# A change to a kernel

A Trainium2 kernel in raw Bass for eight cores. Each change is traced through the code before it is run; then its result is given, and at the end why.

## The inputs

From the reference program:

~~~python
kernel_name = 'mk_xattn_seq_d2_seqx_r2_369d7a'
~~~

The reference program's inputs, by name, type and shape, before any split over the cores:

~~~text
x: float32 [32, 256, 512]
ctx_512: float32 [32, 256, 256]
fside_BxSxS_0: float32 [32, 256, 256]
L0_xattn_a_ln1_g: float32 [512]
L0_xattn_a_ln1_b: float32 [512]
L0_xattn_a_ln2_g: float32 [256]
L0_xattn_a_ln2_b: float32 [256]
L0_xattn_a_Wq: float32 [512, 512]
L0_xattn_a_bq: float32 [512]
L0_xattn_a_Wk: float32 [256, 512]
L0_xattn_a_bk: float32 [512]
L0_xattn_a_Wv: float32 [256, 512]
L0_xattn_a_bv: float32 [512]
L0_xattn_a_Wo: float32 [512, 512]
L0_xattn_a_bo: float32 [512]
L0_xattn_v_ln1_g: float32 [512]
L0_xattn_v_ln1_b: float32 [512]
L0_xattn_v_ln2_g: float32 [256]
L0_xattn_v_ln2_b: float32 [256]
L0_xattn_v_Wq: float32 [512, 512]
L0_xattn_v_bq: float32 [512]
L0_xattn_v_Wk: float32 [256, 512]
L0_xattn_v_bk: float32 [512]
L0_xattn_v_Wv: float32 [256, 512]
L0_xattn_v_bv: float32 [512]
L0_xattn_v_Wo: float32 [512, 512]
L0_xattn_v_bo: float32 [512]
L0_xattn_ln_g: float32 [512]
L0_xattn_ln_b: float32 [512]
L0_xattn_fc_W: float32 [512, 512]
L0_xattn_fc_b: float32 [512]
L1_xattn_Wq: float32 [512, 512]
L1_xattn_bq: float32 [512]
L1_xattn_Wk: float32 [256, 512]
L1_xattn_bk: float32 [512]
L1_xattn_Wv: float32 [256, 512]
L1_xattn_bv: float32 [512]
L1_xattn_Wo: float32 [512, 512]
L1_xattn_bo: float32 [512]
~~~

## The kernel

This version passes the check below. Parts that the changes do not touch are left out, as marked.

~~~python
from contextlib import ExitStack
import concourse.bass as bass
from concourse import mybir
F32 = mybir.dt.float32
F32R = mybir.dt.float32r
ALU = mybir.AluOpType
ACT = mybir.ActivationFunctionType
AX = mybir.AxisListType
P = 128
EPS = 1e-5
HI, LO = 0, 1
N_CORES = 8
VECTORS = [(f"{k}_{name}", width) for k in ("a", "v")
           for name, width in (("g1", 512), ("b1", 512), ("g2", 256), ("b2", 256), ("bq", 512), ("bk", 512), ("bv", 512))]
VECTORS += [("1_bq", 512), ("1_bk", 512), ("1_bv", 512), ("ln_g", 512), ("ln_b", 512)]
ROWS = (("attn", 0, 2), ("fc", 32, 1), ("1", 64, 1))
KEY_WIDTH = 256 + 1
QK_WIDTH, QK_STRIDE, VO_WIDTH = 512 + 256, 512 + 256 + 8, 256 + 512
def build_kernel(nc, x, ctx, ctxT, fside, vectors, key_rows, rows, weights, fc_W, out):
    B, L, D = x.shape
    K, C = ctx.shape[1:]
    E = weights["a"]["qk"].shape[1] * P
    NT, NK, ND, NC, NE = L // P, K // P, D // P, C // P, E // P
    SCALE = float(E) ** -0.5
    ATT = ("a", "v", "1")
# ... lines 26 to 31 left out
    with ExitStack() as stack:
        def sb(name, shape, dt=F32, on=stack):
            return on.enter_context(nc.sbuf_tensor("t_" + name, shape, dt))
        def sem(name):
            return stack.enter_context(nc.semaphore(name))
        M = {k: sb(f"M_{k}", [P, 2, ND, C], F32R) for k in ATT}
# ... lines 38 to 46 left out
        banks = [stack.enter_context(nc.psum_tensor(f"bank{j}", [P, 512], F32)) for j in range(8)]
# ... lines 48 to 57 left out
        NS = 3 * 2
# ... lines 59 to 84 left out
        def pair(name, k):
            return sb(f"{name}_{k}", [P, 2, 2, 256], F32R)
# ... lines 87 to 97 left out
        cT |= {k: pair("cT", k) for k in "av"}
        A0, A1, A2, F0, F1, F2, N0, N1 = banks
        names = """
            x_loaded ctx_loaded fside_loaded ctx1_loaded ctxT1_loaded out0_stored out1_stored
# ... lines 102 to 118 left out
        names += """
            columns_loaded key_row_loaded bias_rows_loaded fc_loaded ident_ready ones_ready
            key_row_spread key_scale_ready key_bias_ready bk_ready G_done G_taken H_done M_high M_split O_high O_split
            m_raw_step m_step m_done m_shift_ready m_copied qk_step drift_ready level_ready
            u_step u_done u_copied row_scaled row_step row_done row_copied fc_high fc_split fc_row_step
        """.split()
        s = {n: sem(n) for n in names}
        def column(name, j=None):
            at, width = vector_at[name]
            return cols[:, at:at + width] if j is None else cols[:, at + j:at + j + 1]
        PIECES = {("qk", "a"): [(0, 1), (1, 2), (2, 3), (3, 4)]}
        def pieces(w, k):
            return PIECES.get((w, k), [(0, 2), (2, 4)])
        def loaded(engine, w, k, chunks=range(NE)):
            slot, uses = {"a": (0, 1), "v": (1, 1), "1": (0, 2)}[k]
            for j, (first, end) in enumerate(pieces(w, k)):
                if first <= chunks[-1] and chunks[0] < end:
                    engine.wait_ge(s[f"{w}_slot{slot}_{j}_loaded"], 16 * uses)
        def WqT(n, e):
            return raw_qk[n % 2][:, e, 0:D]
        def WkT(n, e, width=C):
            return raw_qk[n % 2][:, e, D:D + width]
        def WvT(n, e):
            return raw_vo[n % 2][:, e, 0:C]
        def Wo(n, e):
            return raw_vo[n % 2][:, e, C:VO_WIDTH]
        G_bank, H_bank = [[A0, A1, A2, F0], [A0, A1, A2, F0], [F0, F1]], [[F1, F2], [F1, F2], [F2, F0]]
        u_bank, small_bank, small_at = N0, [A1, A1, F1], [0, 4, 0]
        row_bank, fc_row_bank = {"v": N0, "1": F0}, N1
        def G_of(n, j):
            return G_bank[n][j][:, 0:C] if n < 2 else G_bank[n][j // 2][:, (j % 2) * C:(j % 2 + 1) * C]
        x_rows = x.rearrange("b (t p) d -> b p t d", p=P)
        ctx_rows = ctx.rearrange("b (t p) d -> b p t d", p=P)
        ctxT_rows = ctxT.rearrange("b (t p) d -> b p t d", p=P)
        fside_rows = fside.rearrange("b (t p) d -> b p t d", p=P)
        out_rows = out.rearrange("b (t p) d -> b p t d", p=P)
        SUM_STEPS = ND
        ROW_ADDS = [[(0, 0, 3), (1, 1, 4), (2, 2, 5), (3, 3, 6)], [(0, 4, 9), (1, 5, 10), (2, 6, 11), (3, 7, 12)],
                    [(1, 8, 14), (2, 9, 15), (3, 10, 16)]]
        ROW_STEP_OF = {number: step for adds in ROW_ADDS for _, number, step in adds}
        ROW_KEYS = [(1, 2), (7, 8)]
        ROW_DONE = {"v": 13, "1": 17}
        def row_slot(number):
            return [row_term[:, 0, :], row_term[:, 1, :], rows_of(ctx1_in), rows_of(ctxT1_in)][number % 4]
        ITERATIONS = [(0, "NTAW"), (1, "NTAF"), (2, "NTAFZ"), (3, "AFZ")]
        LAST = B - 1
        assert B == len(ITERATIONS)
        WARM_UP = 9
        def row_tile(t):
            return t * P, P
        def in_tile(tile, half, span):
            return tile[:, half, :, span[0]:span[0] + span[1]]
        def in_bank(bank, span, chunks=2):
            return bank[:, 0:chunks * span[1]].rearrange("p (c l) -> p c l", c=chunks)
        def layer_rows(f):
            return x_in if f == LAST else y
        def layer_keys(f):
            return (kT["v"], rows_split["a"], cT["a"]) if f == LAST else (kT["1"], rows_split["1"], cT["1"])
        def halves(tile, part, half):
            return tile[:, part, 2 * half:2 * half + 2, :].rearrange("p c l -> p (c l)")
        def flat(tile, part):
            return tile[:, part, :, :].rearrange("p c l -> p (c l)")
        def rows_of(tile):
            return tile[:, :, :].rearrange("p c l -> p (c l)")
        def fold_v_was_read(engine):
            engine.wait_ge(s["H_done"], 2)
            engine.wait_ge(s["m_raw_step"], 2 * NE)
            engine.wait_ge(s["row_scaled"], 2 * NE)
            engine.wait_ge(s["m_done"], 2)
            engine.wait_ge(s["G_taken"], 2)
            engine.wait_ge(s["qk_step"], 3)
            engine.wait_ge(s["M_split"], 2)
        def fold_1_was_read(engine):
            engine.wait_ge(s["H_done"], 3)
            engine.wait_ge(s["u_done"], 1)
            engine.wait_ge(s["m_done"], 3)
            engine.wait_ge(s["row_done"], 3)
            engine.wait_ge(s["fc_split"], 1)
# ... lines 197 to 199 left out
            def load_weights(w, n, k, which):
                target = (raw_qk[n % 2][:, :, 0:QK_WIDTH], raw_vo[n % 2][:, :, :])[w == "vo"]
                for j, (first, end) in enumerate(pieces(w, k)):
                    if j in which:
                        sp.dma_start(target[:, first:end, :],
                                     weights[k][w][:, first:end, :]).then_inc(s[f"{w}_slot{n % 2}_{j}_loaded"], 16)
            def load_batch(n):
                sp.wait_ge(s["a_hat_ready"], n)
                sp.dma_start(ctx_in[:, :, :], ctx_rows[n]).then_inc(s["ctx_loaded"], 16)
                sp.wait_ge(s["v_hat_ready"], n)
                sp.dma_start(fside_in[:, :, :], fside_rows[n]).then_inc(s["fside_loaded"], 16)
                if n > 0:
                    sp.wait_ge(s["x_bias_ready"], n)
                    sp.wait_ge(s["x_hat_ready"], n)
                sp.dma_start(x_in[:, :, :], x_rows[n]).then_inc(s["x_loaded"], 16)
            def load_context(f):
                if f == 0:
                    sp.wait_ge(s["row_step"], ROW_STEP_OF[10])
                else:
                    sp.wait_ge(s["rows_1_split"], f)
                sp.dma_start(ctx1_in[:, :, :], ctx_rows[f]).then_inc(s["ctx1_loaded"], 16)
                if f > 0:
                    sp.wait_ge(s["kT_1_split"], f)
                sp.dma_start(ctxT1_in[:, :, :], ctxT_rows[f]).then_inc(s["ctxT1_loaded"], 16)
            def store(z):
                for t in range(NT):
                    sp.wait_ge(s[f"z{t}_ready"], z + 1)
                    sp.dma_start(out_rows[z, :, t], layer_rows(z)[:, t, :]).then_inc(s[f"out{t}_stored"], 16)
# ... lines 228 to 258 left out
        def _(pe):
            PASSES = ((HI, HI), (HI, LO), (LO, HI))
            HIGH_LEFT, LOW_LEFT = PASSES[:2], PASSES[2:]
            HIGH_RIGHT, LOW_RIGHT = PASSES[::2], PASSES[1:2]
            def product3(out, left, right, chunks, passes=PASSES):
                last = passes[-1] if passes in (PASSES, LOW_LEFT, LOW_RIGHT) else None
                for c in range(chunks):
                    for h, g in passes:
                        mm = pe.matmul(out, left(h, c), right(g, c), start=c == 0 and (h, g) == (HI, HI),
                                       stop=c == chunks - 1 and (h, g) == last)
                return mm
            def project(bank, k, source, passes=PASSES, parts=range(NC)):
                for j in parts:
                    at = (j - parts[0]) * L
                    mm = product3(bank[:, at:at + L], lambda h, c: M[k][:, h, c, j * P:(j + 1) * P],
                                  lambda g, c: source[:, g, c, :], ND, passes)
                return mm
            def scores(bank, k, keys, tiles=range(NT), first=0, passes=PASSES):
                for t in tiles:
                    at = first + (t - tiles[0]) * K
                    mm = product3(bank[:, at:at + K], lambda h, c: qT[k][:, h, c, t * P:(t + 1) * P],
                                  lambda g, c: keys[:, g, c, :], NC, passes)
                return mm
            def turn(bank, blocks):
                for j, b in enumerate(blocks):
                    mm = pe.transpose(bank[:, j * P:(j + 1) * P], b, ident[:, :])
                return mm
            def turned_probs(k, tiles=range(NT)):
                return [probs[k][:, t, c * P:(c + 1) * P] for c in range(NK) for t in tiles]
            def mix(bank, k, key_rows, passes=PASSES, parts=range(NC), first=0):
                for j in parts:
                    at = first + (j - parts[0]) * L
                    mm = product3(bank[:, at:at + L], lambda h, c: key_rows[:, h, c, j * P:(j + 1) * P],
                                  lambda g, c: pT[k][:, g, c, :], NK, passes)
                return mm
            def turned_half(tile, half):
                return [tile[:, t, c * P:(c + 1) * P] for c in (2 * half, 2 * half + 1) for t in range(NT)]
            def turned_rows(tile, t):
                return [tile[:, t, c * P:(c + 1) * P] for c in range(ND)]
            def turned_keys(tile):
                return [tile[:, t, c * P:(c + 1) * P] for c in range(NC) for t in range(NK)]
            def attention_out(bank, t):
                for k in "av":
                    for c in range(NC):
                        for h, g in ((HI, HI), (HI, LO), (LO, HI)):
                            mm = pe.matmul(bank[:, :], cT[k][:, h, c, t * P:(t + 1) * P], Wvo[k][:, g, c, :],
                                           start=k == "a" and c == 0 and (h, g) == (HI, HI),
                                           stop=k == "v" and c == NC - 1 and (h, g) == (LO, HI))
                return mm
            def product_rows(bank, tile, t, weight, chunks, passes=PASSES):
                return product3(bank[:, :], lambda h, c: tile[:, h, c, t * P:(t + 1) * P],
                                lambda g, c: weight[:, g, c, :], chunks, passes)
            def turn_x(n):
                pe.wait_ge(s["ident_ready"], 2)
                pe.wait_ge(s["x_hat_ready"], n + 1)
                turn(N0, turned_half(x_hat, 0)).then_inc(s["xT0_done"], 1)
                turn(N1, turned_half(x_hat, 1)).then_inc(s["xT1_done"], 1)
            def turn_keys(n):
                pe.wait_ge(s["a_hat_ready"], n + 1)
                pe.wait_ge(s["xT0_split"], n + 1)
                turn(N0, turned_keys(a_hat)).then_inc(s["kT_a_done"], 1)
                pe.wait_ge(s["v_hat_ready"], n + 1)
                pe.wait_ge(s["xT1_split"], n + 1)
                turn(N1, turned_keys(v_hat)).then_inc(s["kT_v_done"], 1)
            def fold(out, left, right, chunks=range(NE)):
                for e in chunks:
                    mm = pe.matmul(out, left(e), right(e), start=e == 0, stop=e == NE - 1)
                return mm
            def fold_M(n, k):
                pe.wait_ge(s["bk_ready"], n + 1)
                for first, end in pieces("qk", k):
                    loaded(pe, "qk", k, range(first, end))
                    for j in range(ND):
                        mm = fold(G_bank[n][j][:, 0:KEY_WIDTH], lambda e: WqT(n, e)[:, j * P:(j + 1) * P],
                                  lambda e: WkT(n, e, KEY_WIDTH), range(first, end))
                mm.then_inc(s["G_done"], 1)
            def fold_M_half(n, k, half):
                loaded(pe, "qk", k)
                for j in (2 * half, 2 * half + 1):
                    mm = fold(G_of(n, j), lambda e: WqT(n, e)[:, j * P:(j + 1) * P], lambda e: WkT(n, e))
                mm.then_inc(s["G_done"], 1)
            def fold_O(n, k, j, chunks=range(NE)):
                loaded(pe, "vo", k, chunks)
                mm = fold(H_bank[n][j][:, :], lambda e: WvT(n, e)[:, j * P:(j + 1) * P], lambda e: Wo(n, e), chunks)
                if j == NC - 1 and chunks[-1] == NE - 1:
                    mm.then_inc(s["H_done"], 1)
            def spread_key_row():
                pe.wait_ge(s["key_row_loaded"], 16)
                for j, row_banks in enumerate(((F1, N0), (F2, N1))):
                    for row, bank in enumerate(row_banks):
                        pe.matmul(bank[:, 0:KEY_WIDTH], ones[0:1, :], key_row[0:1, j, row, :],
                                  start=True, stop=True).then_inc(s["key_row_spread"], 1)
            def fold_u():
                pe.wait_ge(s["u_step"], NE)
                pe.matmul(u_bank[:, :], ones[:, :], u_part[:, :], start=True, stop=True).then_inc(s["u_done"], 1)
            def fold_m(n, k):
                if n < 2:
                    pe.wait_ge(s["m_step"], (n + 1) * SUM_STEPS)
                    pe.wait_ge(s["qk_step"], 2 * n + 2)
                    part, last = m_part[k], qk[k][:, :]
                else:
                    pe.wait_ge(s["m_raw_step"], 3 * NE)
                    part, last = m_raw, m_raw[:, C:KEY_WIDTH]
                small, at = small_bank[n], small_at[n]
                pe.matmul(small[:, at + NC:at + NC + 1], ones[:, :], last, start=True, stop=True)
                for j in range(NC):
                    mm = pe.matmul(small[:, at + j:at + j + 1], part[:, j * P:(j + 1) * P], ones[:, 0:1],
                                   start=True, stop=True)
                mm.then_inc(s["m_done"], 1)
            def fold_row(k):
                pe.wait_ge(s["row_step"], ROW_DONE[k])
                pe.matmul(row_bank[k][:, :], ones[:, :], row_part[:, :], start=True, stop=True).then_inc(s["row_done"], 1)
            pe.wait_ge(s["ones_ready"], 1)
            for _ in range(WARM_UP):
                pe.matmul(A2[:, 0:P], ones[:, :], ones[:, :], start=True, stop=True)
            spread_key_row()
            fold_M(0, "a")
            pe.wait_ge(s["key_scale_ready"], 2)
            fold_O(0, "a", 0, (0, 1))
            fold_O(0, "a", 1, (0, 1))
            fold_O(0, "a", 0, (2, 3))
            fold_O(0, "a", 1, (2, 3))
            pe.wait_ge(s["G_taken"], 1)
            fold_M(1, "v")
            pe.wait_ge(s["key_bias_ready"], 2)
            turn_x(0)
            pe.wait_ge(s["O_split"], 1)
            pe.wait_ge(s["row_step"], ROW_KEYS[0][-1])
            fold_O(1, "v", 0)
            fold_O(1, "v", 1)
            pe.wait_ge(s["G_taken"], 2)
            fold_m(0, "a")
            fold_m(1, "v")
            pe.wait_ge(s["M_split"], 1)
            pe.wait_ge(s["xT0_split"], 1)
            pe.wait_ge(s["xT1_split"], 1)
            project(A0, "a", xT).then_inc(s["q_a_done"], 1)
            turn_keys(0)
            pe.wait_ge(s["M_split"], 2)
            pe.wait_ge(s["m_copied"], 2)
            project(A1, "v", xT).then_inc(s["q_v_done"], 1)
            pe.wait_ge(s["q_a_split"], 1)
            pe.wait_ge(s["kT_a_split"], 1)
            scores(A2, "a", kT["a"]).then_inc(s["s_a_done"], 1)
            fold_M_half(2, "1", 0)
            fold_row("v")
            pe.wait_ge(s["q_v_split"], 1)
            pe.wait_ge(s["kT_v_split"], 1)
            scores(A0, "v", kT["v"]).then_inc(s["s_v_done"], 1)
            pe.wait_ge(s["O_split"], 2)
            pe.wait_ge(s["row_step"], ROW_KEYS[1][-1])
            fold_M_half(2, "1", 1)
            pe.wait_ge(s["fc_row_step"], ND + 1)
            pe.matmul(fc_row_bank[:, :], ones[:, :], fc_part[:, :], start=True, stop=True).then_inc(s["row_done"], 1)
            pe.wait_ge(s["probs_a"], 1)
            turn(A1, turned_probs("a")).then_inc(s["pT_a_done"], 1)
            fold_O(2, "1", 0)
            pe.wait_ge(s["probs_v"], 1)
            turn(A2, turned_probs("v")).then_inc(s["pT_v_done"], 1)
            pe.wait_ge(s["row_copied"], 1)
            fold_u()
            pe.wait_ge(s["rows_a_split"], 1)
            pe.wait_ge(s["pT_a_split"], 1)
            mix(A0, "a", rows_split["a"]).then_inc(s["c_a_done"], 1)
            pe.wait_ge(s["M_high"], 2 * ND + 1)
            pe.wait_ge(s["M_split"], 3)
            fold_O(2, "1", 1, (0, 1))
            pe.wait_ge(s["rows_v_split"], 1)
            pe.wait_ge(s["pT_v_split"], 1)
            mix(A1, "v", rows_split["v"]).then_inc(s["c_v_done"], 1)
            fold_O(2, "1", 1, (2, 3))
            pe.wait_ge(s["c_a_split"], 1)
            pe.wait_ge(s["c_v_split"], 1)
# ... lines 432 to 434 left out
            turn_x(1)
            fold_m(2, "1")
            attention_out(A1, 1).then_inc(s["attn1_done"], 1)
            turn_keys(1)
            for i, stages in ITERATIONS[1:]:
# ... lines 440 to 453 left out
                if "F" in stages:
                    pe.wait_ge(s["m_copied"], 3)
                    pe.wait_ge(s["o_hat_ready"], NT * f + 1)
                    turn(F1, turned_rows(o_hat, 0)).then_inc(s["oT0_done"], 1)
                    if "Z" in stages:
                        pe.wait_ge(s["c_1_split"], z + 1)
                    pe.wait_ge(s["o_hat_ready"], NT * f + 2)
                    turn(F2, turned_rows(o_hat, 1)).then_inc(s["oT1_done"], 1)
                if "Z" in stages:
                    pe.wait_ge(s["kT_a_split"], a + 1)
                    pe.wait_ge(s["kT_v_split"], a + 1)
                    product_rows(N0, cT["1"], 0, Wvo["1"], NC).then_inc(s["z0_done"], 1)
                    product_rows(N1, cT["1"], 1, Wvo["1"], NC).then_inc(s["z1_done"], 1)
                pe.wait_ge(s["q_a_split"], a + 1)
                pe.wait_ge(s["kT_a_split"], a + 1)
# ... lines 469 to 474 left out
                if "F" in stages:
                    pe.wait_ge(s["fc_split"], 1)
                    pe.wait_ge(s["row_copied"], 3)
                    for t, bank in ((0, F0), (1, F1)):
                        pe.wait_ge(s[f"oT{t}_split"], f + 1)
                        product_rows(bank, oT, t, Wfc, ND).then_inc(s[f"fc{t}_done"], 1)
# ... lines 481 to 502 left out
                if "F" in stages:
                    pe.wait_ge(s["yT0_split"], f + 1)
                    pe.wait_ge(s["yT1_split"], f + 1)
                    project(F1, "1", yT).then_inc(s["q_1_done"], 1)
                if i == LAST:
                    break
# ... lines 509 to 533 left out
            pe.wait_ge(s["z0_ready"], z)
            product_rows(N0, oT, 0, Wfc, ND, HIGH_LEFT)
            pe.wait_ge(s["o0_ready"], f + 1)
            pe.wait_ge(s["o_hat_ready"], NT * f + 2)
            turn(A2, turned_rows(o_hat, 1)).then_inc(s["oT1_done"], 1)
            pe.wait_ge(s["oT0_split"], f + 1)
            product_rows(N0, oT, 0, Wfc, ND, LOW_LEFT).then_inc(s["fc0_done"], 1)
            pe.wait_ge(s["oT1_high"], f + 1)
            pe.wait_ge(s["z1_ready"], z)
            product_rows(N1, oT, 1, Wfc, ND, HIGH_LEFT)
            pe.wait_ge(s["oT1_split"], f + 1)
            product_rows(N1, oT, 1, Wfc, ND, LOW_LEFT).then_inc(s["fc1_done"], 1)
            pe.wait_ge(s["y0_ready"], f + 1)
            turn(A0, turned_rows(layer_rows(f), 0)).then_inc(s["yT0_done"], 1)
# ... lines 548 to 560 left out
            project(A2, "1", yT, LOW_RIGHT, [0]).then_inc(s["q_1_done"], 1)
            project(N1, "1", yT, PASSES, [1]).then_inc(s["q_1_done"], 1)
            pe.wait_ge(s["pT_1_split"], g + 1)
            mix(F2, "1", rows_split["1"], LOW_RIGHT, [0])
# ... lines 565 to 567 left out
            pe.wait_ge(s["kT_1_split"], f + 1)
            scores(F1, "1", keys, [0], passes=HIGH_LEFT)
            pe.wait_ge(s["q_1_split"], f + NC)
            scores(F1, "1", keys, [0], passes=LOW_LEFT).then_inc(s["s_1_done"], 1)
            scores(N0, "1", keys, [1]).then_inc(s["s_1_done"], 1)
            pe.wait_ge(s["c_1_high"], z + 1)
            product_rows(A0, cT["1"], 0, Wvo["1"], NC, HIGH_LEFT)
            for t, bank in ((0, F0), (1, N1)):
                pe.wait_ge(s["exp_1"], f + 1 + t)
                turn(bank, turned_probs("1", [t])).then_inc(s["pT_1_done"], 1)
# ... lines 578 to 588 left out
            pe.wait_ge(s["c_1_high"], f + NC)
            for t, bank in ((0, F1), (1, N0)):
                product_rows(bank, mixed, t, Wvo["1"], NC, HIGH_LEFT)
            pe.wait_ge(s["c_1_split"], f + NC)
            for t, bank in ((0, F1), (1, N0)):
                product_rows(bank, mixed, t, Wvo["1"], NC, LOW_LEFT).then_inc(s[f"z{t}_done"], 1)
        @block.scalar
        def _(act):
            def high(target, source, name, count):
                act.wait_ge(s[name + "_done"], count)
                act.copy(target, source).then_inc(s[name + "_high"], 1)
            def high_q(k, bank, count, parts=range(NC)):
                act.wait_ge(s["m_copied"], 1 + "av1".index(k))
                act.wait_ge(s[f"q_{k}_done"], count)
                for j in parts:
                    at = (j - parts[0]) * L
                    ins = act.activation(qT[k][:, HI, j, :], bank[:, at:at + L], ACT.Identity, bias=m[k][:, j:j + 1])
                ins.then_inc(s[f"q_{k}_high"], 1)
            def high_k(k, bank, count):
                act.wait_ge(s[f"kT_{k}_done"], count)
                act.activation(flat(kT[k], HI), bank[:, :], ACT.Identity,
                               bias=ones[:, 0:1]).then_inc(s[f"kT_{k}_high"], 1)
            def high_x(n):
                high(halves(xT, HI, 0), N0[:, :], "xT0", n + 1)
                high(halves(xT, HI, 1), N1[:, :], "xT1", n + 1)
            def high_keys(n):
                high_k("a", N0, n + 1)
                high_k("v", N1, n + 1)
            def high_rows(k, source, count):
                act.copy(flat(rows_split[k], HI), rows_of(source)).then_inc(s[f"rows_{k}_high"], 1)
            def exponentials(k, bank, count, tiles=range(NT)):
                act.wait_ge(s["bias_" + k], count)
                for t in tiles:
                    at = (t - tiles[0]) * K
                    ins = act.activation(probs[k][:, t, :], bank[:, at:at + K], ACT.Exp, scale=SCALE,
                                         bias=exp_bias[k][:, t:t + 1], accum_out=row_sum[k][:, t:t + 1])
                ins.then_inc(s["exp_" + k], 1)
            def normalise_o(f, t):
                act.wait_ge(s["o_offset_ready"], NT * f + t + 1)
                act.activation(o_hat[:, t, :], o[:, t, :], ACT.Identity, bias=o_offset[:, t:t + 1],
                               scale=o_rstd[:, t:t + 1]).then_inc(s["o_hat_ready"], 1)
            def scale_rows(n, k, chunks):
                numbers = {e: number for e, number, _ in ROW_ADDS[n]}
                for e in chunks:
                    loaded(act, "vo", k, (e,))
                    if e in numbers:
                        target = row_slot(numbers[e])
                        if numbers[e] >= 4:
                            act.wait_ge(s["row_step"], ROW_STEP_OF[numbers[e] - 4])
                    else:
                        target = row_part[:, :]
                        if n > 0:
                            act.wait_ge(s["row_done"], 1)
                    act.activation(target, Wo(n, e), ACT.Identity,
                                   scale=column(k + "_bv", e)).then_inc(s["row_scaled"], 1)
            def copy_u():
                act.wait_ge(s["u_done"], 1)
                act.copy(u["1"][:, :], u_bank[:, :]).then_inc(s["u_copied"], 1)
            def copy_row(bias, bank, count):
                act.wait_ge(s["row_done"], count)
                act.copy(bias[:, :], bank[:, :]).then_inc(s["row_copied"], 1)
            def weigh(k, count):
                act.wait_ge(s["inverse_" + k], count)
                for t in range(NT):
                    ins = act.activation(probs[k][:, t, :], probs[k][:, t, :], ACT.Copy, scale=inverse[k][:, t:t + 1])
                ins.then_inc(s["probs_" + k], 1)
            def take_key_row():
                for j, (k, bank) in enumerate((("a", F1), ("v", F2))):
                    act.wait_ge(s["key_row_spread"], 2 * j + 1)
                    act.copy(key_scale[k][:, :], bank[:, 0:KEY_WIDTH]).then_inc(s["key_scale_ready"], 1)
            def high_M(n, k):
                act.wait_ge(s["level_ready"], n + 1)
                for j in range(ND):
                    act.activation(M[k][:, HI, j, :], G_scaled[:, j, :], ACT.Identity,
                                   scale=column(k + "_g1", j), bias=level[k][:, j:j + 1])
                for j in range(ND):
                    act.wait_ge(s["m_step"], SUM_STEPS * n + j + 1)
                    act.activation(G_scaled[:, j, :], G_scaled[:, j, :], ACT.Identity, scale=column(k + "_g1", j),
                                   bias=level[k][:, j:j + 1]).then_inc(s["M_high"], 1)
            def copy_M(half):
                act.wait_ge(s["G_done"], 3 + half)
                for j in (2 * half, 2 * half + 1):
                    ins = act.copy(M["1"][:, HI, j, :], G_of(2, j))
                ins.then_inc(s["M_high"], 1)
            def high_O(n, k):
                act.wait_ge(s["H_done"], n + 1)
                for j in range(NC):
                    if k == "1":
                        ins = act.copy(Wvo[k][:, HI, j, :], H_bank[n][j][:, :])
                    else:
                        ins = act.activation(Wvo[k][:, HI, j, :], H_bank[n][j][:, :], ACT.Identity,
                                             scale=column(k + "_g2", j))
                ins.then_inc(s["O_high"], 1)
            act.wait_ge(s["ones_ready"], 1)
            act.activation(row_sum["1"][:, 0:1], ones[:, 0:1], ACT.Exp)
            take_key_row()
            act.wait_ge(s["columns_loaded"], 16)
            high_M(0, "a")
            scale_rows(0, "a", range(NE))
            high_O(0, "a")
            high_x(0)
            high_M(1, "v")
            scale_rows(1, "v", range(NE))
            high_O(1, "v")
            fold_v_was_read(act)
            high_q("a", A0, 1)
            high_k("a", N0, 1)
            high_k("v", N1, 1)
            high_rows("a", a_hat, 1)
            high_rows("v", v_hat, 1)
            high_q("v", A1, 1)
            act.wait_ge(s["fc_loaded"], 16)
            for j in range(ND):
                act.activation(Wfc[:, HI, j, :], raw_fc[:, j, :], ACT.Identity, scale=column("ln_g", j))
            exponentials("a", A2, 1)
            weigh("a", 1)
            copy_row(bias_attn, row_bank["v"], 1)
            act.wait_ge(s["fc_row_step"], ND)
            for j in range(ND):
                ins = act.activation(raw_fc[:, j, :], raw_fc[:, j, :], ACT.Identity, scale=column("ln_g", j))
            ins.then_inc(s["fc_high"], 1)
            copy_M(0)
            exponentials("v", A0, 1)
            weigh("v", 1)
            copy_M(1)
            copy_row(bias_fc, fc_row_bank, 2)
            high(flat(pT["a"], HI), A1[:, :], "pT_a", 1)
            scale_rows(2, "1", range(NE))
            high(flat(pT["v"], HI), A2[:, :], "pT_v", 1)
            copy_u()
            high(flat(cT["a"], HI), A0[:, :], "c_a", 1)
            high(flat(cT["v"], HI), A1[:, :], "c_v", 1)
            high_O(2, "1")
            high_x(1)
            high_keys(1)
            for i, stages in ITERATIONS[1:]:
# ... lines 725 to 743 left out
                if "F" in stages:
                    for t, bank in ((0, F1), (1, F2)):
                        high(in_tile(oT, HI, row_tile(t)), in_bank(bank, row_tile(t), ND), f"oT{t}", f + 1)
                    act.wait_ge(s["ctx1_loaded"], 16 * (f + 1))
# ... lines 748 to 768 left out
                if "F" in stages:
                    high_q("1", F1, f + 1)
                    exponentials("1", F2, f + 1)
                if "T" in stages:
# ... lines 773 to 776 left out
            keys, key_rows, mixed = layer_keys(f)
            high_q("1", F1, g + 1)
            act.wait_ge(s["ctx1_loaded"], 16 * (f + 1))
            act.wait_ge(s["c_a_done"], f + 1)
# ... lines 781 to 791 left out
            high(in_tile(yT, HI, row_tile(1)), in_bank(A1, row_tile(1), ND), "yT1", f + 1)
            for j, bank in enumerate((A2, N1)):
                high_q("1", bank, f + 1 + j, [j])
            high(flat(cT["1"], HI), F2[:, :], "c_1", z + 1)
            for t, bank in ((0, F1), (1, N0)):
                exponentials("1", bank, f + 1 + t, [t])
            for t, bank in ((0, F0), (1, N1)):
                high(in_tile(pT["1"], HI, row_tile(t)), in_bank(bank, row_tile(t)), "pT_1", f + 1 + t)
            act.wait_ge(s["attn1_done"], f + 1)
# ... lines 801 to 803 left out
        def _(dve):
            def low(target, source, high, name, count):
                dve.wait_ge(s[name + "_high"], count)
                dve.tensor_tensor(target, source, high, ALU.subtract).then_inc(s[name + "_split"], 1)
            def low_q(k, bank, count, parts=range(NC)):
                dve.wait_ge(s[f"q_{k}_high"], count)
                for j in parts:
                    at = (j - parts[0]) * L
                    ins = dve.scalar_tensor_tensor(out=qT[k][:, LO, j, :], in0=bank[:, at:at + L],
                                                   scalar=m[k][:, j:j + 1], in1=qT[k][:, HI, j, :],
                                                   op0=ALU.add, op1=ALU.subtract)
                ins.then_inc(s[f"q_{k}_split"], 1)
            def low_k(k, bank, count):
                dve.wait_ge(s[f"kT_{k}_high"], count)
                dve.scalar_tensor_tensor(out=flat(kT[k], LO), in0=bank[:, :], scalar=1.0, in1=flat(kT[k], HI),
                                         op0=ALU.add, op1=ALU.subtract).then_inc(s[f"kT_{k}_split"], 1)
            def low_x(n):
                low(halves(xT, LO, 0), N0[:, :], halves(xT, HI, 0), "xT0", n + 1)
                low(halves(xT, LO, 1), N1[:, :], halves(xT, HI, 1), "xT1", n + 1)
            def low_keys(n):
                low_k("a", N0, n + 1)
                low_k("v", N1, n + 1)
            def softmax_bias(k, bank, count, tiles=range(NT)):
                at = slice(tiles[0], tiles[-1] + 1)
                dve.wait_ge(s[f"s_{k}_done"], count)
                dve.tensor_reduce(top[k][:, at], bank[:, 0:len(tiles) * K].rearrange("p (t l) -> p t l", t=len(tiles)),
                                  AX.X, ALU.max).then_inc(s["top_" + k], 1)
                if k != "1":
                    dve.wait_ge(s["top_" + k], count)
                    dve.tensor_scalar(exp_bias[k][:, at], top[k][:, at], -SCALE, None,
                                      ALU.mult).then_inc(s["bias_" + k], 1)
                    return
                dve.wait_ge(s["top_" + k], 2 * count - 1)
                dve.scalar_tensor_tensor(out=total[k][:, at], in0=top[k][:, at], scalar=SCALE, in1=shift[k][:, at],
                                         op0=ALU.mult, op1=ALU.add).then_inc(s["top_" + k], 1)
                dve.wait_ge(s["top_" + k], 2 * count)
                dve.tensor_tensor(exp_bias[k][:, at], shift[k][:, at], total[k][:, at],
                                  ALU.subtract).then_inc(s["bias_" + k], 1)
            def invert(k, count, tiles=range(NT)):
                at = slice(tiles[0], tiles[-1] + 1)
                dve.wait_ge(s["exp_" + k], count)
                dve.reciprocal(inverse[k][:, at], row_sum[k][:, at]).then_inc(s["inverse_" + k], 1)
            def weigh(k, count):
                invert(k, count)
                dve.wait_ge(s["inverse_" + k], count)
                for t in range(NT):
                    ins = dve.tensor_scalar(probs[k][:, t, :], probs[k][:, t, :], inverse[k][:, t:t + 1], None, ALU.mult)
                ins.then_inc(s["probs_" + k], 1)
            def add_shift(source):
                dve.wait_ge(s["u_copied"], 1)
                for t in range(NT):
                    ins = dve.tensor_tensor_reduce(o_hat[:, t, :], source[:, t, :], u["1"][:, :], SCALE, u0["1"][:, 0:1],
                                                   ALU.mult, ALU.add, shift["1"][:, t:t + 1])
                ins.then_inc(s["shift_1"], 1)
            def take_moments_of_keys(n):
                dve.wait_ge(s["ctx_loaded"], 16 * (n + 1))
                for t in range(NK):
                    dve.bn_stats(stats[:, NT + t, :], ctx_in[:, t, :])
                dve.wait_ge(s["fside_loaded"], 16 * (n + 1))
                for t in range(NK):
                    dve.bn_stats(stats[:, NT + NK + t, :], fside_in[:, t, :])
            def take_moments_of_queries(n):
                dve.wait_ge(s["x_loaded"], 16 * (n + 1))
                for t in range(NT):
                    ins = dve.bn_stats(stats[:, t, :], x_in[:, t, :])
                ins.then_inc(s["moments_step"], 1)
            def finish_moments(n):
                dve.wait_ge(s["moments_step"], 2 * n + 1)
                if n > 0:
                    dve.wait_ge(s["v_hat_ready"], n)
                for j in range(NS):
                    ins = dve.bn_aggr(moments[:, j, :], stats[:, j, :])
                ins.then_inc(s["moments_step"], 1)
                dve.wait_ge(s["moments_step"], 2 * n + 2)
                dve.tensor_scalar(neg_mean[:, :], moments[:, :, 0], -1.0, None, ALU.mult)
                dve.tensor_scalar(var[:, :], moments[:, :, 1], EPS, None, ALU.add).then_inc(s["var_ready"], 1)
# ... lines 880 to 891 left out
            def add_fc(f, t, bank):
                dve.wait_ge(s["o_bias_ready"], NT * f + t + 1)
                dve.wait_ge(s[f"fc{t}_done"], f + 1)
                if 0 < f < LAST:
                    dve.wait_ge(s[f"out{t}_stored"], 16 * f)
                dve.tensor_tensor(layer_rows(f)[:, t, :], bank[:, :], o[:, t, :], ALU.add).then_inc(s[f"y{t}_ready"], 1)
            def add_output(z, t, bank, weighed):
                dve.wait_ge(s["y_bias_ready"], z + 1)
                dve.wait_ge(s["inverse_1"], weighed)
                dve.wait_ge(s[f"z{t}_done"], z + 1)
                rows_here = layer_rows(z)[:, t, :]
                dve.scalar_tensor_tensor(out=rows_here, in0=bank[:, :], scalar=inverse["1"][:, t:t + 1], in1=rows_here,
                                         op0=ALU.mult, op1=ALU.add).then_inc(s[f"z{t}_ready"], 1)
            def take_key_bias():
                for j, (k, bank) in enumerate((("a", N0), ("v", N1))):
                    dve.wait_ge(s["key_row_spread"], 2 * j + 2)
                    dve.wait_ge(s["key_scale_ready"], j + 1)
                    dve.tensor_tensor(key_bias[k][:, :], bank[:, 0:KEY_WIDTH], key_scale[k][:, :],
                                      ALU.subtract).then_inc(s["key_bias_ready"], 1)
# ... lines 911 to 924 left out
            def scale_raw_m(n, k):
                dve.wait_ge(s["m_raw_step"], NE * (n + 1))
                dve.wait_ge(s["key_bias_ready"], n + 1)
                if n > 0:
                    dve.wait_ge(s["G_taken"], n)
                dve.tensor_tensor(m_part[k][:, :], m_raw[:, 0:C], key_scale[k][:, 0:C], ALU.mult)
                dve.tensor_tensor_reduce(key_term[:, :], m_raw[:, :], key_bias[k][:, :], 1.0, 0.0,
                                         ALU.mult, ALU.add, qk_first[k][:, :]).then_inc(s["qk_step"], 1)
# ... lines 933 to 945 left out
            def sum_m(n, k):
                dve.wait_ge(s["G_taken"], n + 1)
                for j in range(ND):
                    if j > 0:
                        dve.wait_ge(s["m_step"], SUM_STEPS * n + j)
                    dve.scalar_tensor_tensor(out=m_part[k][:, :], in0=G_scaled[:, j, :], scalar=column(k + "_b1", j),
                                             in1=m_part[k][:, :], op0=ALU.mult, op1=ALU.add).then_inc(s["m_step"], 1)
                dve.tensor_tensor_reduce(qk_terms[:, :], column(k + "_b1"), drift[k][:, :], 1.0, qk_first[k][:, 0:1],
                                         ALU.mult, ALU.add, qk[k][:, :]).then_inc(s["qk_step"], 1)
            def low_M(n, k):
                for j in range(ND):
                    dve.wait_ge(s["M_high"], ND * n + j + 1)
                    ins = dve.tensor_tensor(M[k][:, LO, j, :], G_scaled[:, j, :], M[k][:, HI, j, :], ALU.subtract)
                ins.then_inc(s["M_split"], 1)
            def add_key_rows(n, k):
                dve.wait_ge(s["O_high"], n + 1)
                for j in range(NC):
                    step = ROW_KEYS[n][j]
                    if step == 1:
                        dve.tensor_scalar(row_part[:, :], H_bank[n][j][:, :], column(k + "_b2", j), None,
                                          ALU.mult).then_inc(s["row_step"], 1)
                        continue
                    dve.wait_ge(s["row_step"], step - 1)
                    dve.scalar_tensor_tensor(out=row_part[:, :], in0=H_bank[n][j][:, :], scalar=column(k + "_b2", j),
                                             in1=row_part[:, :], op0=ALU.mult, op1=ALU.add).then_inc(s["row_step"], 1)
            def add_bias_row(k, name):
                at, count = next((at, count) for n, at, count in ROWS if n == name)
                dve.wait_ge(s["bias_rows_loaded"], 48)
                dve.wait_ge(s["row_step"], ROW_DONE[k] - 1)
                part = slice(at, at + count)
                dve.tensor_tensor(row_part[part, :], row_part[part, :], bias_rows[part, :],
                                   ALU.add).then_inc(s["row_step"], 1)
            def sum_rows(target, chunk, weight, done):
                dve.tensor_scalar(target[:, :], chunk(0), weight(0), None, ALU.mult).then_inc(s[done], 1)
                for e in range(1, NE):
                    dve.wait_ge(s[done], e)
                    dve.scalar_tensor_tensor(out=target[:, :], in0=chunk(e), scalar=weight(e),
                                             in1=target[:, :], op0=ALU.mult, op1=ALU.add).then_inc(s[done], 1)
            def split_M(n, k, halves=(0, 1)):
                for half in halves:
                    dve.wait_ge(s["M_high"], ND * n + half + 1)
                    for j in (2 * half, 2 * half + 1):
                        ins = dve.tensor_tensor(M[k][:, LO, j, :], G_of(n, j), M[k][:, HI, j, :], ALU.subtract)
                if halves[-1] == 1:
                    ins.then_inc(s["M_split"], 1)
            def split_O(n, k):
                dve.wait_ge(s["O_high"], n + 1)
                for j in range(NC):
                    if k == "1":
                        ins = dve.tensor_tensor(Wvo[k][:, LO, j, :], H_bank[n][j][:, :], Wvo[k][:, HI, j, :], ALU.subtract)
                    else:
                        ins = dve.scalar_tensor_tensor(out=Wvo[k][:, LO, j, :], in0=H_bank[n][j][:, :],
                                                       scalar=column(k + "_g2", j), in1=Wvo[k][:, HI, j, :],
                                                       op0=ALU.mult, op1=ALU.subtract)
                ins.then_inc(s["O_split"], 1)
            def copy_m(n, k):
                small, at = small_bank[n], small_at[n]
                dve.wait_ge(s["m_done"], max(n + 1, 2))
                if k == "1":
                    dve.tensor_copy(m[k][:, :], small[:, at:at + NC])
                    dve.tensor_scalar(u0[k][:, :], small[:, at + NC:at + NC + 1], SCALE, None,
                                      ALU.mult).then_inc(s["m_copied"], 1)
                    return
                dve.tensor_scalar(m_shift[k][:, :], small[:, at + NC:at + NC + 1], 1.0 / C, None,
                                  ALU.mult).then_inc(s["m_shift_ready"], 1)
                dve.wait_ge(s["m_shift_ready"], n + 1)
                dve.tensor_scalar(m[k][:, :], small[:, at:at + NC], m_shift[k][:, 0:1], None,
                                  ALU.add).then_inc(s["m_copied"], 1)
            take_key_bias()
            dve.wait_ge(s["columns_loaded"], 16)
            sum_raw_m(0, "a")
            scale_raw_m(0, "a")
            take_G(0, "a")
            sum_m(0, "a")
            low_M(0, "a")
            take_moments_of_keys(0)
            take_moments_of_queries(0)
            finish_moments(0)
            add_key_rows(0, "a")
            split_O(0, "a")
            sum_raw_m(1, "v")
            scale_raw_m(1, "v")
            take_G(1, "v")
            low_x(0)
            sum_m(1, "v")
            low_M(1, "v")
            copy_m(0, "a")
            copy_m(1, "v")
            add_key_rows(1, "v")
            split_O(1, "v")
            n, a = 1, 0
            fold_v_was_read(dve)
            low_q("a", A0, 1)
            low_k("a", N0, 1)
            low_k("v", N1, 1)
            low_q("v", A1, 1)
            add_bias_row("v", "attn")
            softmax_bias("a", A2, 1)
            invert("a", 1)
            dve.wait_ge(s["fc_loaded"], 16)
            sum_rows(fc_part, lambda e: raw_fc[:, e, :], lambda e: column("ln_b", e), "fc_row_step")
            dve.wait_ge(s["bias_rows_loaded"], 48)
            dve.wait_ge(s["fc_row_step"], ND)
            dve.tensor_tensor(fc_part[32:33, :], fc_part[32:33, :], bias_rows[32:33, :], ALU.add).then_inc(s["fc_row_step"], 1)
            split_M(2, "1", (0,))
            softmax_bias("v", A0, 1)
            invert("v", 1)
            loaded(dve, "qk", "1")
            sum_rows(u_part, lambda e: WqT(2, e), lambda e: WkT(2, e, KEY_WIDTH)[:, C:KEY_WIDTH], "u_step")
            split_M(2, "1", (1,))
            low(flat(pT["a"], LO), A1[:, :], flat(pT["a"], HI), "pT_a", 1)
            take_moments_of_keys(1)
            take_moments_of_queries(1)
            finish_moments(1)
            low(flat(pT["v"], LO), A2[:, :], flat(pT["v"], HI), "pT_v", 1)
            low(flat(cT["a"], LO), A0[:, :], flat(cT["a"], HI), "c_a", 1)
            sum_raw_m(2, "1")
            low(flat(cT["v"], LO), A1[:, :], flat(cT["v"], HI), "c_v", 1)
            split_O(2, "1")
            add_attention(0, 0, A2)
            low_x(1)
            copy_m(2, "1")
            add_attention(0, 1, A1)
            low_keys(1)
            for i, stages in ITERATIONS[1:]:
# ... lines 1071 to 1079 left out
                if i == 1:
                    fold_1_was_read(dve)
                for t, bank in ((0, F1), (1, F2)):
                    low(in_tile(oT, LO, row_tile(t)), in_bank(bank, row_tile(t), ND), in_tile(oT, HI, row_tile(t)),
                        f"oT{t}", f + 1)
                if "N" in stages:
                    take_moments_of_queries(n)
                if "Z" in stages:
                    add_output(z, 0, N0, z + 1)
                softmax_bias("a", A2, a + 1)
                if "N" in stages:
                    finish_moments(n)
                if "Z" in stages:
                    add_output(z, 1, N1, z + 1)
                softmax_bias("v", A0, a + 1)
                weigh("a", a + 1)
                weigh("v", a + 1)
                add_fc(f, 0, F0)
                add_fc(f, 1, F1)
                low(flat(pT["a"], LO), A1[:, :], flat(pT["a"], HI), "pT_a", a + 1)
                low(flat(pT["v"], LO), A2[:, :], flat(pT["v"], HI), "pT_v", a + 1)
# ... lines 1101 to 1107 left out
                if i == LAST:
                    break
                low_q("1", F1, f + 1)
                dve.wait_ge(s["y1_ready"], f + 1)
                add_shift(y)
# ... lines 1113 to 1122 left out
            add_shift(y)
            low_q("1", F1, g + 1)
            add_attention(f, 0, A2)
            add_attention(f, 1, A1)
# ... lines 1127 to 1130 left out
            invert("1", g + 1)
            add_fc(f, 0, N0)
            add_fc(f, 1, N1)
            low(in_tile(yT, LO, row_tile(0)), in_bank(A0, row_tile(0), ND), in_tile(yT, HI, row_tile(0)), "yT0", f + 1)
            low(flat(pT["1"], LO), F0[:, :], flat(pT["1"], HI), "pT_1", g + 1)
            low(in_tile(yT, LO, row_tile(1)), in_bank(A1, row_tile(1), ND), in_tile(yT, HI, row_tile(1)), "yT1", f + 1)
            dve.wait_ge(s["y1_ready"], f + 1)
            add_shift(layer_rows(f))
            for j, bank in enumerate((A2, N1)):
                low_q("1", bank, f + 1 + j, [j])
            dve.wait_ge(s["shift_1"], f + 1)
            for t, bank in ((0, F1), (1, N0)):
                softmax_bias("1", bank, f + 1 + t, [t])
            low(flat(cT["1"], LO), F2[:, :], flat(cT["1"], HI), "c_1", z + 1)
            for t, bank in ((0, F0), (1, N1)):
                low(in_tile(pT["1"], LO, row_tile(t)), in_bank(bank, row_tile(t)), in_tile(pT["1"], HI, row_tile(t)),
                    "pT_1", f + 1 + t)
# ... lines 1148 to 1152 left out
            for t in range(NT):
                invert("1", f + 1 + t, [t])
            add_output(f, 0, F1, f + 1)
            add_output(f, 1, N0, f + 2)
        @block.gpsimd
        def _(pool):
# ... lines 1159 to 1165 left out
            def normalise(target, source, at):
                for t in range(2):
                    ins = pool.tensor_scalar(target[:, t, :], source[:, t, :], rstd[:, at + t:at + t + 1],
                                             offset[:, at + t:at + t + 1], ALU.mult, ALU.add)
                return ins
# ... lines 1171 to 1187 left out
            def scale_o(f, t):
                count, at = NT * f + t + 1, slice(t, t + 1)
                pool.wait_ge(s["o_var_ready"], count)
                pool.tensor_tensor(o_rstd[:, at], o_var[:, at], power[:, 0:1], ALU.pow).then_inc(s["o_rstd_ready"], 1)
                pool.wait_ge(s["o_rstd_ready"], count)
                pool.tensor_tensor(o_offset[:, at], o_neg_mean[:, at], o_rstd[:, at],
                                   ALU.mult).then_inc(s["o_offset_ready"], 1)
            def low(target, source, high, name, count):
                pool.wait_ge(s[name + "_high"], count)
                pool.tensor_tensor(target, source, high, ALU.subtract).then_inc(s[name + "_split"], 1)
            def low_rows(k, source, count):
                low(flat(rows_split[k], LO), rows_of(source), flat(rows_split[k], HI), "rows_" + k, count)
            def add_x_bias(a):
                pool.wait_ge(s["x_loaded"], 16 * (a + 1))
                pool.wait_ge(s["row_copied"], 1)
                if a > 0:
                    pool.wait_ge(s["o1_ready"], a)
                for t in range(NT):
                    ins = pool.tensor_tensor(x_bias[:, t, :], x_in[:, t, :], bias_attn[:, :], ALU.add)
                ins.then_inc(s["x_bias_ready"], 1)
            def add_o_bias(f, t):
                pool.wait_ge(s["o_hat_ready"], NT * f + t + 1)
                pool.wait_ge(s["row_copied"], 2)
                pool.tensor_tensor(o[:, t, :], o[:, t, :], bias_fc[:, :], ALU.add).then_inc(s["o_bias_ready"], 1)
            def add_y_bias(f):
                pool.wait_ge(s["yT1_done"], f + 1)
                pool.wait_ge(s["shift_1"], f + 1)
                rows_here = layer_rows(f)
                for t in range(NT):
                    ins = pool.tensor_tensor(rows_here[:, t, :], rows_here[:, t, :], bias_1[:, :], ALU.add)
                ins.then_inc(s["y_bias_ready"], 1)
            def place_key_bias(n, k):
                if n == 2:
                    pool.wait_ge(s["G_done"], 1)
                    pool.wait_ge(s["m_raw_step"], NE)
                pool.tensor_copy(raw_qk[n % 2][:, :, QK_WIDTH:QK_WIDTH + 1],
                                 column(k + "_bk").unsqueeze(2)).then_inc(s["bk_ready"], 1)
            def add_rows(n, chunks=range(NE)):
                for e, number, step in ROW_ADDS[n]:
                    if e not in chunks:
                        continue
                    pool.wait_ge(s["row_step"], step - 1)
                    pool.wait_ge(s["row_scaled"], NE * n + e + 1)
                    pool.tensor_tensor(row_part[:, :], row_part[:, :], row_slot(number),
                                       ALU.add).then_inc(s["row_step"], 1)
# ... lines 1233 to 1282 left out
def kernel(**inputs):
# ... lines 1284 to 1288 left out
    def dram(name, a, split=False):
        parts = np.split(np.asarray(a), N_CORES) if split else [a] * N_CORES
        for core, part in enumerate(parts):
            arrays[core][name] = np.ascontiguousarray(part)
        first = arrays[0][name]
        return nc.dram_tensor(name, first.shape, mybir.dt.from_np(first.dtype), kind="ExternalInput").ap()
# ... lines 1295 to 1315 left out
    out = nc.dram_tensor("out", x.shape, F32, kind="ExternalOutput").ap()
# ... lines 1317 to 1320 left out
~~~

## The check

Each version is built for the chip and then run in the instruction-level simulator with its race detector on. The run must end, and the outputs must be finite and agree with the reference within bounds. A version can fail by a data race, a semaphore race, a deadlock, NaN or inf, wrong values, a read of memory that it has not written, or a refusal by the build. The simulator fills memory that was never written with NaN and refuses most reads of bytes that still belong to an earlier tile.

## Change 1, to the kernel above

~~~diff
--- before.py
+++ after.py
@@ -143,7 +143,7 @@
         def Wo(n, e):
             return raw_vo[n % 2][:, e, C:VO_WIDTH]
         G_bank, H_bank = [[A0, A1, A2, F0], [A0, A1, A2, F0], [F0, F1]], [[F1, F2], [F1, F2], [F2, F0]]
-        u_bank, small_bank, small_at = N0, [A1, A1, F1], [0, 4, 0]
+        u_bank, small_bank, small_at = N0, [A1, A2, F1], [0, 0, 0]
         row_bank, fc_row_bank = {"v": N0, "1": F0}, N1
         def G_of(n, j):
             return G_bank[n][j][:, 0:C] if n < 2 else G_bank[n][j // 2][:, (j % 2) * C:(j % 2 + 1) * C]
@@ -385,15 +385,15 @@
             pe.wait_ge(s["O_split"], 1)
             pe.wait_ge(s["row_step"], ROW_KEYS[0][-1])
             fold_O(1, "v", 0)
-            fold_O(1, "v", 1)
             pe.wait_ge(s["G_taken"], 2)
             fold_m(0, "a")
-            fold_m(1, "v")
             pe.wait_ge(s["M_split"], 1)
             pe.wait_ge(s["xT0_split"], 1)
             pe.wait_ge(s["xT1_split"], 1)
             project(A0, "a", xT).then_inc(s["q_a_done"], 1)
             turn_keys(0)
+            fold_O(1, "v", 1)
+            fold_m(1, "v")
             pe.wait_ge(s["M_split"], 2)
             pe.wait_ge(s["m_copied"], 2)
             project(A1, "v", xT).then_inc(s["q_v_done"], 1)
@@ -689,11 +689,11 @@
             high_x(0)
             high_M(1, "v")
             scale_rows(1, "v", range(NE))
+            high_k("a", N0, 1)
+            high_k("v", N1, 1)
             high_O(1, "v")
             fold_v_was_read(act)
             high_q("a", A0, 1)
-            high_k("a", N0, 1)
-            high_k("v", N1, 1)
             high_rows("a", a_hat, 1)
             high_rows("v", v_hat, 1)
             high_q("v", A1, 1)
@@ -1000,7 +1000,7 @@
                 ins.then_inc(s["O_split"], 1)
             def copy_m(n, k):
                 small, at = small_bank[n], small_at[n]
-                dve.wait_ge(s["m_done"], max(n + 1, 2))
+                dve.wait_ge(s["m_done"], n + 1)
                 if k == "1":
                     dve.tensor_copy(m[k][:, :], small[:, at:at + NC])
                     dve.tensor_scalar(u0[k][:, :], small[:, at + NC:at + NC + 1], SCALE, None,
@@ -1030,14 +1030,14 @@
             sum_m(1, "v")
             low_M(1, "v")
             copy_m(0, "a")
+            low_k("a", N0, 1)
+            low_k("v", N1, 1)
             copy_m(1, "v")
             add_key_rows(1, "v")
             split_O(1, "v")
             n, a = 1, 0
             fold_v_was_read(dve)
             low_q("a", A0, 1)
-            low_k("a", N0, 1)
-            low_k("v", N1, 1)
             low_q("v", A1, 1)
             add_bias_row("v", "attn")
             softmax_bias("a", A2, 1)
~~~

### Trace

1. Hunks, in order.
 - `small_bank, small_at`: fold "v" sums go to A2 at 0, not A1 at 4.
 - PE: `fold_O(1, "v", 1)` (F2) and `fold_m(1, "v")` (A2) now follow `project(A0, ...)` and `turn_keys(0)` (N0, N1).
 - ACT: both `high_k` calls (kT a and v, banks N0 and N1) precede `high_O(1, "v")` and `fold_v_was_read(act)`.
 - `copy_m`: waits for `m_done` at `n + 1`, so 1, 2, 3.
 - DVE: both `low_k` calls sit between `copy_m(0)` and `copy_m(1)`, before `fold_v_was_read(dve)`.

2. Does `copy_m(0, "a")` collide with PE in its bank? `fold_m(0)` writes A1 columns 2, 0, 1, and its last matmul raises `m_done` to 1. DVE then reads A1[0:3]. The next PE write to A1 was `fold_m(1)` and is now `project(A1, "v")`, behind `m_copied` 2. The first m_copied increment is copy_m(0), the second copy_m(1), both on DVE, whose queue is strict FIFO. The old `max(n + 1, 2)` protected a shared bank that is no longer shared.

3. Is A2 free for `fold_m(1)`? It held G chunk 2 of fold v, and PE passed `G_taken` 2. Columns 0 to 2 are written with start=True and no accumulation, so cleared bits harm nothing. `copy_m(1)` waits for 2 and reads A2[0:3]. `scores(A2, "a")` comes after PE's `m_copied` 2. Fold "1" keeps F1 at 0 and waits for 3.

4. F2: `fold_O(1, "v", 1)` needs fold a's readers finished. PE has already waited for `O_split` 1 and `row_step` 2. `H_done` becomes 2 only there (j=1, last chunk 3), and `high_O(1)` reads F1 and F2 after it. `add_key_rows(1)` and `split_O(1)` follow `O_high` 2. Readers stay apart.

5. N0 and N1: `turn_keys(0)` waits for `xT0_split` and `xT1_split`. ACT reads after kT_a_done 1 and kT_v_done 1, and DVE after kT_a_high and kT_v_high. The next N0 write, `fold_row("v")`, is behind PE's `kT_a_split` 1. The fc row in N1 is behind `kT_v_split` 1.

6. Cycle search.
 - ACT: `high_M(1)` takes m_step 5 to 8 from DVE `sum_m(1)`. `scale_rows(1)` needs row_step 3 to 6, from Pool after DVE's first two key rows. `high_k` then needs `turn_keys(0)`.
 - PE reaches it after G_taken 2, m_step 4, qk_step 2, M_split 1 and both xT splits, all produced by DVE before `copy_m(0)`.
 - DVE's `low_k` needs `high_k`, which needs no DVE work later than `sum_m(1)`.
 - PE then does F2 and `fold_m(1)` with m_step 8 and qk_step 4, already reached. `copy_m(1)` completes, M_split 2 and m_copied 2 open A1.
 - ACT gets H_done 2 and m_done 2 for the guard. No cycle on these three queues.

7. Could Pool close one? `turn_keys` needs `a_hat_ready` and `v_hat_ready`. If Pool ran `add_rows(1)` (first wait row_step 8) before normalising the keys, DVE would be stuck in `low_k` before step 7. Pool's main sequence and `normalise_batch` are left out. `x_hat_ready`, its sibling, is needed by `turn_x(0)` before any fold_O(1), but this does not prove the position of a_hat.

8. What does `fold_v_was_read` guard? H_done 2 covers raw_vo[1] on PE, row_scaled 8 its ACT reads; m_raw_step 8 and G_taken 2 cover raw_qk[1]; m_done 2, qk_step 3 and M_split 2 cover scratch. Such a guard means later tiles reuse those bytes. Is kT among them? The allocations around `pair` are left out. If kT lies in raw_qk[1], order survives: `high_M(1)` waited for m_step 8, and `sum_m(1)` began after G_taken 2. `take_G` and `sum_raw_m` are left out.

9. If kT lay over raw_vo[1], `high_k` would write while `fold_O(1, "v", 1)` reads `WvT` and `Wo`: a data race. Over G_scaled, M_split 2 would be missing on ACT. The printed lines do not place kT there, so this stays an open risk rather than a finding.

10. `high_q("a")` keeps its guard, `m_copied` 1 and `q_a_done`. `low_q("a")` still follows q_a_high. kT biases use `ones`, ready from the start. Values are unchanged, since each product has the same operands.

11. Weighing: banks, counts and visible queues all close. The riskiest access is the early write of kT before the fold guard; for raw_qk[1] the wait on `m_step` in `high_M` closes it, elsewhere only the hidden layout does. A race there would come first, a Pool deadlock second. On the printed lines the forecast is a pass, with reduced confidence.

Verdict before the run: it passes the check (chance of passing: 57 in 100).

### Result

The version passed the check. It also gave the right result on a Trainium2 chip.

## Why change 1 passed

A near version failed with a data race:

~~~text
PsumBankConflict: PSUM bank conflict (core 0): PE WRITE(bank1) and the earlier DVE READ(bank1) both use PSUM bank 1, partitions 0-31, and nothing orders them: the earlier instruction is DVE instruction #84 and engine PE is only synchronized with DVE instructions through #78.
[cut]
~~~

From that version to this one:

~~~diff
--- before.py
+++ after.py
@@ -144,5 +144,5 @@
             return raw_vo[n % 2][:, e, C:VO_WIDTH]
         G_bank, H_bank = [[A0, A1, A2, F0], [A0, A1, A2, F0], [F0, F1]], [[F1, F2], [F1, F2], [F2, F0]]
-        u_bank, small_bank, small_at = N0, [A1, A1, F1], [0, 4, 0]
+        u_bank, small_bank, small_at = N0, [A1, A2, F1], [0, 0, 0]
         row_bank, fc_row_bank = {"v": N0, "1": F0}, N1
         def G_of(n, j):
~~~

The pair of accesses at risk is `copy_m(0, "a")` and `fold_m(1, "v")`. The new `dve.wait_ge(s["m_done"], n + 1)` lets DVE read `small_bank[0]`, A1 columns 0 to 2, once `m_done` is 1. PE makes no wait on `m_copied` before `fold_m(1, "v")`.

The near version differs only in `small_bank, small_at`: `[A1, A1, F1], [0, 4, 0]`. There PE wrote A1 columns 4 to 6 while DVE could still be reading A1, and disjoint columns do not help. A1 is `banks[1]`, the message's `bank1`. The unordered DVE read #84 is the second one in `copy_m(0, "a")`. Before `fold_m(1, "v")` PE's latest wait on DVE is `qk_step` 4, raised by the last instruction of `sum_m(1, "v")`. With that as #78, the four subtractions of `low_M(1, "v")` are #79 to #82, and the two reads of A1 are #83 and #84.

`[A1, A2, F1], [0, 0, 0]` moves PE's second write to A2. The next PE write to A1 is `project(A1, "v", xT)`, behind `pe.wait_ge(s["m_copied"], 2)`. A2 was released by `G_taken` 2, and `scores(A2, ...)` also follows `m_copied` 2.

In the kernel before the change, `max(n + 1, 2)` held both copies until both folds were done. The deciding rule is in the Trainium skill's page on PSUM, and the message shows it: two engines on the same bank and quadrant need an order, whatever the columns.

The trace in hindsight. The forecast was right. Steps 2 and 3 decided it: separate banks, `m_done` 1 and 2, and `m_copied` 2 before either bank is written again. Step 2 also named what the old `max(n + 1, 2)` protected.



Steps 7, 8 and 9 rested on left-out lines: Pool's main order and the bytes under kT. The pass settles both for the simulator: no Pool deadlock, and no reported race from writing kT ahead of `fold_v_was_read`. The correct result on a chip agrees, though one result there does not prove every timing.

To carry over. When a wait on a later count is weakened so that one engine may read a PSUM result earlier, check whether the other engine's next write goes to the same bank, even at other columns, and which wait orders it after the read.
